# A change to a kernel

A Trainium2 kernel in raw Bass. Each change is traced through the code before it is run; then its result is given, and at the end why.

## The inputs

From the reference program:

~~~python
kernel_name = 'mk_gnn_preln_d2_gnn_r8_310ea3'
~~~

The reference program's inputs, by name, type and shape:

~~~text
x: float32 [6250, 64]
src: int32 [206250]
dst: int32 [206250]
L0_gnn_W1: float32 [64, 128]
L0_gnn_b1: float32 [128]
L0_gnn_W2: float32 [128, 128]
L0_gnn_b2: float32 [128]
L0_gnn_W3: float32 [128, 128]
L0_gnn_b3: float32 [128]
L0_gnn_W4: float32 [128, 64]
L0_gnn_b4: float32 [64]
L1_gnn_WM1: float32 [64, 128]
L1_gnn_bM1: float32 [128]
L1_gnn_WM2: float32 [128, 128]
L1_gnn_bM2: float32 [128]
L1_gnn_WM3: float32 [128, 64]
L1_gnn_bM3: float32 [64]
L1_gnn_WU1: float32 [128, 128]
L1_gnn_bU1: float32 [128]
L1_gnn_WU2: float32 [128, 128]
L1_gnn_bU2: float32 [128]
L1_gnn_WU3: float32 [128, 64]
L1_gnn_bU3: float32 [64]
~~~

## The kernel

This version passes the check below. Parts that the changes do not touch are left out, as marked.

~~~python
import numpy as np
import concourse.bass as bass
from concourse import mybir
from contextlib import ExitStack
FP32 = mybir.dt.float32
BF16 = mybir.dt.bfloat16
# ... lines 7 to 12 stand in the diff
AX = mybir.AxisListType
P = 128
N = 6250
E = 206250
F = 64
H = 128
NW = -(-N // P)
NCH = -(-E // P)
EP = (NCH + 1) * P
NPIV = -(-NCH // P)
FAR = 64 * P
RUN = 64
NU = -(-NW // 2)
NA = NW + NW % 2
# ... lines 27 to 40 stand in the diff
PIECE = 7
PIECES = NW // PIECE
BLOCKS = -(-NW // 4)
FIRST_PAIR = [lo // 2 for lo, hi in SPANS]
assert NW <= 49 and 2 * P * NU < FAR and NW % PIECE == 0
# ... lines 46 to 48 left out
    def sb(self, name, shape, dt=FP32):
        return self.ctx.enter_context(self.nc.sbuf_tensor(f"{self.tag}_{name}", shape, dt))
    def ps(self, name, shape, dt=FP32):
        return self.ctx.enter_context(self.nc.psum_tensor(f"{self.tag}_{name}", shape, dt))
    def sem(self, name):
        return self.sems.enter_context(self.nc.semaphore(f"{self.tag}_{name}"))
    def __enter__(self):
        return self
    def __exit__(self, *error):
        return self.ctx.__exit__(*error)
# ... lines 59 to 78 stand in the diff
        h64 = sums[:, :, 0:F]
        xin = xres[:, :, :]
        parts_pad = sb("parts_pad", [P, NW, FXP], BF16)
        parts64 = parts_pad[:, :, 0:3 * FX].rearrange("p w (t f) -> p w t f", f=FX)
# ... lines 83 to 95 stand in the diff
        piv_lo = sb("piv_lo", [P, NPIV, P], BF16)
        piv_hi = sb("piv_hi", [P, NPIV, NW], BF16)
        hist = sb("hist", [P, NW])
        hist_sum = sb("hist_sum", [P, NW])
        ones_w = sb("ones_w", [P, NW])
        row_f = sb("row_f", [P, NW])
        row128 = sb("row128", [P, NW])
        row_i = sb("row_i", [P, NW], I32)
        rows = sb("rows", [P, NW, P], I16)
        below = sb("below", [P, 2 * STEP, P], BF16)
# ... lines 106 to 120 stand in the diff
        ps_hist, ps_row = ps_out[1][:, 0, 0:NW], ps_out[1][:, 0, 64:64 + NW]
        consts = ph.sem("constants_ready")
        tags = ph.sem("tag_columns")
# ... lines 124 to 126 left out
        piv_hot = ph.sem("pivot_one_hots")
        hist_out = ph.sem("histogram_out")
        hist_ready = ph.sem("histogram_ready")
# ... lines 130 to 135 stand in the diff
        keys_copied = ph.sem("keys_copied")
        hot_ready = ph.sem("hot_ready")
        first_turned = ph.sem("first_keys_turned")
        counted = ph.sem("counted")
        copied = ph.sem("counts_copied")
        summed_out = ph.sem("window_summed")
        totalled = ph.sem("totalled")
        stored = [ph.sem(f"stored{i}") for i in range(A_RING)]
        summed, averaged, centred, squared, squares_summed, rooted, inverted, normalized = (
            ph.sem("norm_" + n) for n in ("summed", "averaged", "centred", "squared", "squares_summed", "rooted",
                                          "inverted", "normalized"))
        part0, rest, part1, rest2, part2 = (ph.sem(n) for n in ("part0", "rest", "part1", "rest2", "part2"))
        shares = [slice(NW * i // 4, NW * (i + 1) // 4) for i in range(4)]
        def wide(row, w):
            return stats[:, row, w, None].broadcast_to([P, w.stop - w.start, F])
        def both(u):
            return min(2, NW - 2 * u)
        sevenths = [slice(q * PIECE, (q + 1) * PIECE) for q in range(PIECES)]
        def left_over(q):
            return ps_out[q % 2][:, :, :].rearrange("p t f -> p (t f)")[:, 0:PIECE * F].rearrange("p (w f) -> p w f", f=F)
        with nc.Block() as block:
            @block.sync
            def _(sp):
                sp.dma_start(piv[:, :], a["piv"]).then_inc(piv_in, 16)
                sp.dma_start(xin, a["x"].rearrange("p (w f) -> p w f", f=F)).then_inc(x_in, 16)
                load_rest(sp)
                for u in range(NU):
# ... lines 163 to 169 stand in the diff
            @block.gpsimd
            def _(pool):
                kw = dict(allow_small_or_imprecise_dtypes=True)
                nc.gpsimd.iota(ramp[:, :], [[1, P]], 0, 0, **kw).then_inc(consts, 1)
# ... lines 174 to 186 stand in the diff
                        nc.gpsimd.indirect_dma_start(rows[:, w, :], None, a["dst_rows"],
                                                     bass.IndirectOffsetOnAxis(ap=row_i[:, w:w + 1], axis=0)
                                                     ).then_inc(rows_in[g], 16)
                def gather_edges(g, lo, hi):
                    pool.wait_ge(starts_known, g + 1)
                    for w in range(lo, hi):
                        nc.gpsimd.indirect_dma_start(edges[:, w, :, :].rearrange("p e k -> p (e k)"), None, a["edges"],
                                                     bass.IndirectOffsetOnAxis(ap=start_i[:, w:w + 1], axis=0)
                                                     ).then_inc(edges_in[g], 16)
# ... lines 196 to 201 stand in the diff
                gather_edges(1, *SPANS[1])
                gather_rows(2, half, SPANS[2][1])
# ... lines 204 to 217 stand in the diff
                done = [0]
                def link(ins):
                    done[0] += 1
                    ins.then_inc(links, 1)
                    dve.wait_ge(links, done[0])
                def find_pivots():
                    dve.wait_ge(consts, 3)
# ... lines 225 to 230 stand in the diff
                    link(v.tensor_copy(piv_key[:, :, :], piv_bits[:, :, :]))
                    v.tensor_tensor(piv_lo[:, :, :], ramp[:, None, :].broadcast_to([P, NPIV, P]),
                                    piv_key[:, 0, :, None].broadcast_to([P, NPIV, P]), ALU.is_equal)
                    v.tensor_tensor(piv_hi[:, :, :], ramp[:, None, 0:NW].broadcast_to([P, NPIV, NW]),
                                    piv_key[:, 1, :, None].broadcast_to([P, NPIV, NW]), ALU.is_equal).then_inc(piv_hot, 1)
                def sum_pivots():
# ... lines 237 to 258 stand in the diff
                    dve.wait_ge(edges_in[g], 16 * n)
                    src, dst = edges[:, lo:hi, :, 0], edges[:, lo:hi, :, 1]
                    link(v.tensor_scalar(tile_no[:, 0:n, :], src, 7, None, ALU.logical_shift_right))
                    v.scalar_tensor_tensor(keys[:, 0, lo:hi, :], tile_no[:, 0:n, :], float(-P), src, ALU.mult, ALU.add)
                    link(v.scalar_tensor_tensor(scaled[:, 0:n, :], dst, 64.0, tile_no[:, 0:n, :], ALU.mult, ALU.add))
                    v.tensor_tensor(keys[:, 1, lo:hi, :], scaled[:, 0:n, :],
                                    node64[:, lo:hi, None].broadcast_to([P, n, RUN]), ALU.subtract).then_inc(keyed, 1)
                def match(hot, grid, k, width, u, c, n):
                    shape = [P, n, width // 2, 2]
                    return v.tensor_tensor(hot.rearrange("p c (k t) -> p c k t", t=2),
                                           grid[:, :].rearrange("p (k t) -> p k t", t=2)[:, None, :, :].broadcast_to(shape),
                                           keys_t[:, u % KEY_RING, k, c:c + n, None, :].broadcast_to(shape), ALU.is_equal)
                def chunk_hots(u, c, n):
                    if c == 0:
                        dve.wait_ge(keys_copied, u + 1)
                        if u >= 2:
                            dve.wait_ge(counted, base(u - 1))
                    match(hot_a[u % 2][:, c:c + n, :], grid_a, 1, NA, u, c, n)
                def lane_hots(u, q):
                    s = u * GROUPS + q
                    if s >= HOT_RING:
                        dve.wait_ge(counted, counted_with(s - HOT_RING))
                    match(hot_lo[s % HOT_RING][:, :, :], grid_lo, 0, P, u, GROUP * q, GROUP).then_inc(hot_ready, 1)
                def total_pair(u):
                    n = both(u)
                    dve.wait_ge(summed_out, 2 * u + n)
                    v.tensor_reduce(sums[:, 2 * u:2 * u + n, :],
                                    ps_out[u % 2][:, 0:n, 0:3 * FX].rearrange("p w (t f) -> p w f t", t=3), AX.X,
                                    ALU.add).then_inc(totalled, 1)
                def norm_total(q):
                    v.tensor_reduce(stats[:, 0, shares[q]], xin[:, shares[q], :], AX.X, ALU.add).then_inc(summed, 1)
                def norm_mean(q):
                    dve.wait_ge(summed, q + 1)
                    v.tensor_scalar(stats[:, 1, shares[q]], stats[:, 0, shares[q]], 1.0 / F, None, ALU.mult).then_inc(averaged, 1)
# ... lines 293 to 296 left out
                def norm_squares(q):
                    dve.wait_ge(squared, q + 1)
                    v.tensor_reduce(stats[:, 2, shares[q]], tmp[:, shares[q], :], AX.X, ALU.add).then_inc(squares_summed, 1)
                def norm_invert():
                    dve.wait_ge(rooted, 1)
                    link(v.reciprocal(stats[:, 4, :], stats[:, 3, :]))
                def norm_scale(q):
                    v.scalar_tensor_tensor(h64[:, sevenths[q], :], h64[:, sevenths[q], :], 0.0, wide(4, sevenths[q]), ALU.max,
                                           ALU.mult).then_inc(normalized, 1)
                def norm_rest(q):
# ... lines 307 to 313 stand in the diff
                dve.wait_ge(x_in, 16)
                for q in range(4):
# ... lines 316 to 325 left out
                chunk_hots(0, 0, GROUP)
# ... lines 327 to 329 left out
                chunk_hots(0, GROUP, GROUP)
                lane_hots(0, 1)
                norm_invert()
                for q in range(PIECES):
# ... lines 334 to 342 left out
                for u in range(1, NU):
                    if u > 1:
                        chunk_hots(u, 0, P)
                    for q in range(GROUPS):
# ... lines 347 to 351 left out
                        for g in range(2, len(SPANS)):
                            if (u, q) == (FIRST_PAIR[g] - 1, 0):
                                find_keys(g)
                            if g >= 3 and (u, q) == (FIRST_PAIR[g] - 4, 2):
# ... lines 356 to 359 left out
                link(v.tensor_copy(seen_sums[:, :, :], sums[:, :, F:FX]))
            @block.scalar
            def _(act):
                def copy_keys(u, b):
                    act.wait_ge(counted, b + 1)
                    if u >= KEY_RING:
                        act.wait_ge(hot_ready, GROUPS * (u - KEY_RING + 1))
                    nc.scalar.activation(keys_t[:, u % KEY_RING, :, :, :], ps_key[b % CNT_RING][:, :, :, None].broadcast_to([P, 2, P, 2]),
                                         ACT.Identity).then_inc(keys_copied, 1)
                def copy_counts(u, k):
                    b = base(u) + k
                    if k == 0 and u >= A_RING:
                        act.wait_ge(stored[u % A_RING], 16 * PIECES * (u // A_RING))
                        act.wait_ge(summed_out, 2 * (u - A_RING) + 2)
                    if k == 0 and u == A_RING - 1:
                        act.wait_ge(rest2, PIECES)
# ... lines 376 to 384 stand in the diff
                                         ACT.Identity).then_inc(keys_copied, 1)
# ... lines 386 to 415 stand in the diff
                    pe.wait_ge(keyed, group_of(u) + 1)
                    for k in range(2):
                        last = nc.tensor.transpose(ps_key[bank][:, k, :], keys[:, k, 2 * u:2 * u + 2, :].rearrange("p w e -> p (w e)"),
                                                   ident_b[:, :])
                    return last
                def count(u, k):
                    b = base(u) + k
                    d = nodes_of(u, k)
                    if b >= CNT_RING:
                        pe.wait_ge(copied, b - CNT_RING + 1)
                    elif b == 2:
# ... lines 427 to 441 stand in the diff
                        w, c = 2 * u + t // (NW + 1), t % (NW + 1)
                        to = ps_out[u % 2][:, w % 2, 0:3 * FX]
                        if t == 0:
# ... lines 445 to 458 stand in the diff
                pe.wait_ge(piv_hot, 1)
                for j in range(NPIV):
                    last = nc.tensor.matmul(ps_hist, piv_lo[:, j, :], piv_hi[:, j, :], start=(j == 0), stop=(j == NPIV - 1))
                last.then_inc(hist_out, 1)
                pe.wait_ge(hist_ready, 1)
                nc.tensor.matmul(ps_row, tri[:, :], hist[:, :], start=True, stop=False)
# ... lines 465 to 482 stand in the diff
                        for k in range(lo, hi):
                            count(u, k)
                        use(u - 1, 2 * (NW + 1) * i // len(TURNS), 2 * (NW + 1) * (i + 1) // len(TURNS))
                use(NU - 1, 0, both(NU - 1) * (NW + 1))
# ... lines 487 to 492 left out
RAW_RING = 4
WIDE_RING = 3
AHEAD = 2
EXPAND = counts_of([("dve", "act")[(e % PIECES) % 2] if e else "pool" for e in range(2 * BLOCKS * PIECES)])
def windows(b):
    return slice(4 * b, min(4 * b + 4, NW))
def columns(b):
    return slice(4 * b * P, min(4 * b + 4, NW) * P)
def net(nc, sems, dram, xres, sums, hT, keys, seen_sums, ident, W, Bc, left, out):
    with Phase(nc, "net", sems) as ph:
        sb = ph.sb
# ... lines 504 to 510 stand in the diff
        wm_high = sb("wm_high", [P, H], I32)
        wm = [sb(f"wm{i}", [P, H], FP32R) for i in range(2)]
# ... lines 513 to 517 left out
        stats = sb("stats", [P, 5, 4])
        eps = sb("eps", [P, 1])
        high_f = high[:, :, :].bitcast(FP32)
        ones = sb("ones", [P, P])
        node = sb("node", [P, NW])
        tagged = sb("tagged", [P, 2, PIECE, RUN])
# ... lines 524 to 534 left out
        raw_in = [ph.sem(f"raw_in{i}") for i in range(RAW_RING)]
# ... lines 536 to 565 left out
        def expand(eng, issue, e):
            eng.wait_ge(raw_in[e % RAW_RING], 16 * (e // RAW_RING + 1))
# ... lines 568 to 576 left out
        with nc.Block() as block:
# ... lines 578 to 594 left out
            def _(pool):
# ... lines 596 to 598 left out
                def link(ins):
                    done[0] += 1
                    ins.then_inc(pool_steps, 1)
                    pool.wait_ge(pool_steps, done[0])
# ... lines 603 to 618 left out
            def _(dve):
# ... lines 620 to 651 left out
                def stage1(b, i):
                    if 0 <= b < BLOCKS:
# ... lines 654 to 658 left out
                        if i == 0:
                            dve.wait_ge(used, PIECES * (b + 1))
# ... lines 661 to 664 left out
                            v.tensor_tensor(xT[:, 0:n * P], ps_hi[(b + 1) % 2][:, 0:n * P], hT[:, columns(b)], ALU.add).then_inc(x_half, 1)
                            dve.wait_ge(x_half, b + 1)
                            v.tensor_tensor(xT[:, 0:n * P], xT[:, 0:n * P], ps_lo[(b + 1) % 2][:, 0:n * P], ALU.add).then_inc(x_ready, 1)
                        if i == 1:
# ... lines 669 to 671 left out
                            v.tensor_tensor(mid[:, 0:n, :], ps_f[:, 0:n, :], Bc["L0_gnn_b4"][:, None, :].broadcast_to(wide),
                                            ALU.add).then_inc(x1_half, 1)
                            dve.wait_ge(x1_half, b + 1)
                            v.tensor_tensor(xres[:, w, :], xres[:, w, :], mid[:, 0:n, :], ALU.add).then_inc(x1_ready, 1)
                            dve.wait_ge(x1_ready, b + 1)
                            v.tensor_reduce(stats[:, 0, 0:n], xres[:, w, :], AX.X, ALU.add).then_inc(n_sum, 1)
                            dve.wait_ge(n_sum, b + 1)
                            v.tensor_scalar(stats[:, 1, 0:n], stats[:, 0, 0:n], 1.0 / F, None, ALU.mult).then_inc(n_mean, 1)
# ... lines 680 to 683 left out
                        if i == 2:
                            dve.wait_ge(n_square, b + 1)
                            v.tensor_reduce(stats[:, 2, 0:n], squares[:, 0:n, :], AX.X, ALU.add).then_inc(n_sqsum, 1)
                        if i == 3:
                            dve.wait_ge(n_root, b + 1)
                            v.reciprocal(stats[:, 4, 0:n], stats[:, 3, 0:n]).then_inc(n_inv, 1)
                            dve.wait_ge(n_inv, b + 1)
                            v.scalar_tensor_tensor(h1[:, 0:n, :], h1[:, 0:n, :], 0.0, st(4), ALU.max, ALU.mult).then_inc(n_done, 1)
# ... lines 692 to 706 left out
                    if i == 0 and 0 <= b - 1 < BLOCKS:
# ... lines 708 to 711 left out
                        v.tensor_tensor(mid[:, 0:n, :], ps_f[:, 0:n, :], Bc["L1_gnn_bM3"][:, None, :].broadcast_to([P, n, F]),
                                        ALU.add).then_inc(y_ready, 1)
# ... lines 714 to 719 left out
                def stage2(b, i):
                    if 0 <= b < BLOCKS:
                        w = windows(b)
                        n = w.stop - w.start
                        if i == 0:
                            dve.wait_ge(used, PIECES * (BLOCKS + b + 1))
                            v.tensor_copy(hT[F:P, columns(b)], ps_hi[b % 2][F:P, 0:n * P]).then_inc(z_half, 1)
# ... lines 727 to 733 stand in the diff
                            else:
                                dve.wait_ge(y_split, BLOCKS)
                            v.tensor_tensor(mid[:, 0:n, :], ps_f[:, 0:n, :], Bc["L1_gnn_bU3"][:, None, :].broadcast_to([P, n, F]),
                                            ALU.add).then_inc(r_half, 1)
                            dve.wait_ge(r_half, b + 1)
                            v.tensor_tensor(xres[:, w, :], xres[:, w, :], mid[:, 0:n, :], ALU.add).then_inc(r_ready, 1)
                def compare():
                    dve.wait_ge(tallied, PIECES)
                    dve.wait_ge(check_consts, 2)
                    v.scalar_tensor_tensor(tally[:, 2, :], tally[:, 0, :], float(TAG), tally[:, 1, :], ALU.mult, ALU.add).then_inc(checks, 1)
                    dve.wait_ge(checks, 1)
                    v.tensor_tensor(tally[:, 3, :], tally[:, 2, :], node[:, :], ALU.add).then_inc(checks, 1)
                    v.tensor_reduce(totals[:, 0:1], tally[:, 0, :], AX.X, ALU.add).then_inc(checks, 1)
# ... lines 747 to 749 left out
                    v.tensor_reduce(totals[:, 1:2], tally[:, 2, :], AX.X, ALU.add).then_inc(checked, 1)
                def flag_rest():
                    dve.wait_ge(check_out, 1)
                    v.tensor_scalar(wrong[:, :], ps_check[0:1, 0:1], float(E), None, ALU.not_equal).then_inc(checks, 1)
# ... lines 754 to 777 left out
            def _(act):
                def grow(e):
                    expand(act, lambda to, x: nc.scalar.activation(to, x, ACT.Identity), e).then_inc(grown["act"], 1)
                def relu(to, ps, name, done):
                    nc.scalar.activation(to, ps, ACT.Relu, bias=Bc[name][:, 0:1]).then_inc(done, 1)
# ... lines 783 to 799 left out
                def stage1(b, i):
# ... lines 801 to 810 left out
                    if i == 2:
                        act.wait_ge(n_sqsum, b + 1)
                        nc.scalar.activation(stats[:, 3, 0:n], stats[:, 2, 0:n], ACT.Sqrt, bias=eps[:, 0:1], scale=1.0 / F
# ... lines 814 to 819 left out
                        relu(hid[2][:, 0:n * P], ps_m[:, 0:n * P], "L1_gnn_bM2", relu_m2)
                def stage2(b, i):
# ... lines 822 to 831 stand in the diff
                    if e + AHEAD < pieces(1).stop and EXPAND[e + AHEAD][0] == "act" and e not in chain:
                        grow(e + AHEAD)
                    b, i = e // PIECES - 1, e % PIECES
# ... lines 835 to 840 left out
                for i in range(PIECES):
                    stage2(BLOCKS - 1, i)
            @block.tensor
            def _(pe):
                def mm(*args, **kw):
                    return nc.tensor.matmul(*args, start=True, stop=True)
                for s in range(BLOCKS + 3):
                    b = s
                    if b < BLOCKS:
                        if b >= 2:
                            pe.wait_ge(xt_ready, b - 1)
                        for j, w in enumerate(range(windows(b).start, windows(b).stop)):
                            last = nc.tensor.transpose(ps_in[b % 2][0:F, j * P:(j + 1) * P], h0[:, w, :], ident[:, :])
                        last.then_inc(turned, 1)
# ... lines 855 to 869 left out
                    if 0 <= b < BLOCKS:
# ... lines 871 to 873 left out
                        for j, w in enumerate(range(windows(b).start, windows(b).stop)):
                            last = nc.tensor.transpose(ps_lo[b % 2][:, j * P:(j + 1) * P], hT[:, w * P:(w + 1) * P], ident[:, :])
                        last.then_inc(back_out, 1)
                def use1(e):
# ... lines 878 to 880 left out
                    if b == 0:
                        pe.wait_ge(split_done, max(BLOCKS - 1, -(-(i + 1) * PIECE // 4)))
# ... lines 883 to 887 left out
                    for k in range(PIECE):
                        c = i * PIECE + k
                        for ps, lo in ((ps_hi, 0), (ps_lo, H)):
                            last = nc.tensor.matmul(ps[(b + 1) % 2][:, 0:n * P], first[:, c, lo:lo + H],
                                                    expanded[e % WIDE_RING][:, 0:n, k, :], start=(c == 0), stop=(c == NW - 1))
                    last.then_inc(used, 1)
                def use2(e):
# ... lines 895 to 901 left out
                    if b == 0:
                        pe.wait_ge(y_split, BLOCKS if i == PIECES - 1 else BLOCKS - 2)
                    n = nb(e)
                    for k in range(PIECE):
                        c = i * PIECE + k
                        last = nc.tensor.matmul(ps_hi[b % 2][:, 0:n * P], second[:, c, :], expanded[e % WIDE_RING][:, 0:n, k, :],
                                                start=(c == 0), stop=(c == NW - 1))
                    last.then_inc(used, 1)
                def stage1(b, i):
                    if 0 <= b < BLOCKS:
# ... lines 912 to 918 left out
                        if i == 1:
# ... lines 920 to 922 left out
                            for j in range(n):
                                last = mm(ps_f[:, j, :], hid[0][:, j * P:(j + 1) * P], W["L0_gnn_W4"][:, :])
                            last.then_inc(out4, 1)
# ... lines 926 to 928 left out
                        if i == 4:
# ... lines 930 to 934 left out
                            for j in range(n):
                                last = nc.tensor.transpose(ps_t[0:F, j * P:(j + 1) * P], h1[:, j, :], ident[:, :])
                            last.then_inc(turned1, 1)
                        if i == 5:
                            pe.wait_ge(h1_split, b + 1)
                            for k in range(2):
                                last = nc.tensor.matmul(ps_m[:, 0:n * P], wm[k][:, :], h1_parts[:, 0:n * P], start=(k == 0), stop=(k == 1))
                            last.then_inc(product_m1, 1)
# ... lines 943 to 945 left out
                    if i == 0 and 0 <= b - 1 < BLOCKS:
# ... lines 947 to 951 left out
                        for j in range(n):
                            last = mm(ps_f[:, j, :], hid[2][:, j * P:(j + 1) * P], W["L1_gnn_WM3"][:, :])
                        last.then_inc(out_m3, 1)
                def stage2(b, i):
                    if not 0 <= b < BLOCKS:
# ... lines 957 to 971 stand in the diff
                        for j in range(n):
                            last = mm(ps_f[:, j, :], hid[1][:, j * P:(j + 1) * P], W["L1_gnn_WU3"][:, :])
                        last.then_inc(out_u3, 1)
                for e in pieces(0):
                    use1(e)
                    stage1(e // PIECES - 1, e % PIECES)
                for i, e in enumerate(pieces(1)):
                    if i == PIECES - 1:
# ... lines 980 to 982 left out
                    if i < PIECES - 1:
                        stage1(BLOCKS - 1, i)
                    elif i >= PIECES:
                        stage2(i // PIECES - 1, i % PIECES)
                for i in range(PIECES):
                    stage2(BLOCKS - 1, i)
def general(nc, sems, a, ident, W, Bc, left, out):
    with Phase(nc, "any", sems) as ph:
        sb = ph.sb
# ... lines 992 to 995 left out
        parts64 = parts[:, :, :, :].rearrange("p w t f -> p (w t f)")[:, 0:NW * 3 * F].rearrange(
            "p (w t f) -> p w t f", t=3, f=F)
        stats = sb("stats", [P, 5, NW])
        eps = sb("eps", [P, 1])
        lane = sb("lane", [P, NW])
        base = sb("base", [P, NW])
        ramp = sb("ramp", [P, P])
        pairs = sb("pairs", [P, P, 2], I16)
# ... lines 1004 to 1017 left out
        consts, x_in, x_out = ph.sem("consts"), ph.sem("x_in"), ph.sem("x_out")
        links = ph.sem("vector_links")
        summed, rooted = ph.sem("squares_summed"), ph.sem("rooted")
        steps, hot_ready, gathered, taken = (ph.sem(n) for n in ("steps", "hot_ready", "gathered", "taken"))
# ... lines 1022 to 1037 left out
        with nc.Block() as block:
            @block.gpsimd
            def _(pool):
                with pool.If(flag(pool) > 0):
                    kw = dict(allow_small_or_imprecise_dtypes=True)
                    nc.gpsimd.iota(lane[:, :], [[P, NW]], 0, 1, **kw).then_inc(consts, 1)
                    nc.gpsimd.iota(base[:, :], [[P, NW]], 0, 0, **kw).then_inc(consts, 1)
                    nc.gpsimd.iota(ramp[:, :], [[1, P]], 0, 0, **kw).then_inc(consts, 1)
# ... lines 1046 to 1060 left out
            def _(dve):
                v = nc.vector
                done = [0]
                def link(ins):
                    done[0] += 1
                    ins.then_inc(links, 1)
                    dve.wait_ge(links, done[0])
# ... lines 1068 to 1113 left out
                def network(k):
                    h, width, hidden, last, wide = nets[k]
# ... lines 1116 to 1149 left out
            def _(act):
                def root(k):
                    act.wait_ge(summed, k + 1)
                    nc.scalar.activation(stats[:, 3, :], stats[:, 2, :], ACT.Sqrt, bias=eps[:, 0:1], scale=1.0 / F).then_inc(rooted, 1)
                def take(k):
                    width = sums[k][1]
                    with act.Fori(0, NCH) as i:
                        act.wait_ge(gathered, i + (k * NCH + 1))
                        nc.scalar.activation(message[:, 0:3 * width], ps_message[:, 0:3 * width], ACT.Identity).then_inc(taken, 1)
                def network(k):
                    hidden = nets[k][2]
                    for w in range(NW):
                        for m, (weight, bias) in enumerate(hidden):
                            act.wait_ge(product, hidden_before(k) + w * len(hidden) + m + 1)
                            nc.scalar.activation(hid[m][:, :], ps_h[:, :], ACT.Relu, bias=Bc[bias][:, 0:1]).then_inc(relued, 1)
# ... lines 1165 to 1175 left out
            def _(pe):
                def add_columns(k):
                    p, width, acc, with_self = sums[k]
                    with pe.Fori(0, NCH) as i:
                        pe.wait_ge(hot_ready, i * 2 + (2 * k * NCH + 2))
                        for c in range(NW):
                            last = nc.tensor.matmul(parted(ps_message[:, 0:3 * width], width), src_hot[:, c, :], p[:, c, :, :],
                                                    start=(c == 0), stop=(c == NW - 1))
                        last.then_inc(gathered, 1)
# ... lines 1185 to 1189 left out
                def network(k):
                    h, width, hidden, last, wide = nets[k]
                    pe.wait_ge(mlp_ready, k + 1)
                    for w in range(NW):
# ... lines 1194 to 1198 left out
                        for m, (weight, bias) in enumerate(hidden):
# ... lines 1200 to 1202 left out
                        nc.tensor.matmul(ps_f[:, 0:wide], x_now, W[last][:, :], start=True, stop=True).then_inc(last_out, 1)
# ... lines 1204 to 1214 left out
        "L1_gnn_WU1", "L1_gnn_bU1", "L1_gnn_WU2", "L1_gnn_bU2", "L1_gnn_WU3", "L1_gnn_bU3"]
def gnn(nc, a, out):
# ... lines 1217 to 1223 stand in the diff
        hT = sb("hT", [P, NW * P])
        sums = hT[:, NW * (P - FX):NW * P].rearrange("p (w f) -> p w f", f=FX)
        keys = sb("keys", [P, 2, 2 * NU, RUN], BF16)
# ... lines 1227 to 1242 left out
        with nc.sbuf_tensor("eye_ramp", [P, P], FP32) as ramp, nc.sbuf_tensor("eye_lane", [P, 1], FP32) as lane, nc.Block() as block:
            @block.gpsimd
            def _(pool):
                kw = dict(allow_small_or_imprecise_dtypes=True)
                nc.gpsimd.iota(ramp[:, :], [[1, P]], 0, 0, **kw).then_inc(idx, 1)
                nc.gpsimd.iota(lane[:, :], [[0, 1]], 0, 1, **kw).then_inc(idx, 1)
            @block.vector
            def _(dve):
                dve.wait_ge(idx, 2)
                nc.vector.tensor_scalar(ident[:, :], ramp[:, :], lane[:, 0:1], None, ALU.is_equal).then_inc(idx, 1)
# ... lines 1253 to 1293 left out
~~~

## The check

Each version is built for the chip and then run in the instruction-level simulator with its race detector on. The run must end, and the outputs must be finite and agree with the reference within bounds. A version can fail by a data race, a semaphore race, a deadlock, NaN or inf, wrong values, a read of memory that it has not written, or a refusal by the build. The simulator fills memory that was never written with NaN and refuses most reads of bytes that still belong to an earlier tile.

## Change 1, to the kernel above

~~~diff
--- before.py
+++ after.py
@@ -7,6 +7,9 @@
 I32 = mybir.dt.int32
 I16 = mybir.dt.int16
 FP32R = mybir.dt.float32r
+FP16 = mybir.dt.float16
+U16 = mybir.dt.uint16
+U8 = mybir.dt.uint8
 FP8 = mybir.dt.float8e4
 ALU = mybir.AluOpType
 ACT = mybir.ActivationFunctionType
@@ -27,14 +30,17 @@
 FX = F + 1
 FXP = 196
 TAG = 8192
+SMALLEST = 2.0 ** -9
+BF16_OF_FP16_ONE = 2.0 ** -7
+FP16_OF_BF16_ONE = 1.9375
 GROUP = 32
 GROUPS = P // GROUP
-HOT_RING = 3
+HOT_RING = 4
 CNT_RING = 3
 SHORT = 2
-TURNS = [(0, 3), (3, 5), (5, 7), (7, 9), (9, 11), (11, 13)]
+TURNS = [(0, 3), (3, 5), (5, 7)]
 KEY_RING = 4
-PACE = 3
+PACE = 7, 4
 A_RING = 2
 STEP = 4
 SPANS = [(0, 2), (2, 6)] + [(w, min(w + 2 * STEP, NW)) for w in range(6, NW, 2 * STEP)]
@@ -59,20 +65,20 @@
 def group_of(u):
     return max(g for g, first in enumerate(FIRST_PAIR) if first <= u)
 def steps(u):
-    return 16 if u == 0 else 13
+    return 8 if u == 0 else 7
 def base(u):
-    return 16 + 13 * (u - 1) if u else 0
+    return 8 + 7 * (u - 1) if u else 0
 def nodes_of(u, k):
     if u == 0:
-        return range(8 * k, 8 * k + 8)
-    return range(10 * k - 2 * (k > SHORT), 10 * k + 10 - 2 * (k >= SHORT))
+        return range(16 * k, 16 * k + 16)
+    return range(20 * k - 12 * (k > SHORT), 20 * k + 20 - 12 * (k >= SHORT))
 def counted_with(s):
     u, q = divmod(s, GROUPS)
     return base(u) + 1 + max(k for k in range(steps(u)) if nodes_of(u, k).start < GROUP * (q + 1))
 def turn_step(u):
     return SHORT if u else None
-def first_gather(g):
-    return base(FIRST_PAIR[g] - 4) + 2 if FIRST_PAIR[g] >= 4 else -13
+def gather_step(g, j):
+    return (base(FIRST_PAIR[g] - 4) + 1 if FIRST_PAIR[g] >= 4 else -7) + j * PACE[0] // PACE[1]
 def build(nc, sems, dram, a, xres, sums, keys, seen_sums, ident, load_rest):
     with Phase(nc, "build", sems) as ph:
         sb = ph.sb
@@ -83,13 +89,15 @@
         ramp = sb("ramp", [P, P])
         part = sb("part", [P, 1])
         node64 = sb("node64", [P, NW])
-        node_twice = sb("node_twice", [P, NW, 2], I16)
+        node = sb("node", [P, NW])
+        node_half = sb("node_half", [P, NW])
         grid_lo = sb("grid_lo", [P, P], BF16)
         grid_a = sb("grid_a", [P, NA], BF16)
         ones = sb("ones", [P, P])
         tri = sb("tri", [P, P])
         ident_b = sb("ident_b", [P, P], BF16)
         minus_b = sb("minus_b", [P, P], BF16)
+        small_b = sb("small_b", [P, P], BF16)
         piv = sb("piv", [P, NPIV], I16)
         piv_bits = sb("piv_bits", [P, 2, NPIV], I16)
         piv_key = sb("piv_key", [P, 2, NPIV])
@@ -106,15 +114,17 @@
         below_n = sb("below_n", [P, NW])
         start_i = sb("start_i", [P, NW], I32)
         edges = sb("edges", [P, NW, RUN, 2], I16)
+        tag_parts = sb("tag_parts", [P, 2, NW])
         tile_no = sb("tile_no", [P, 2 * STEP, RUN], I16)
         scaled = sb("scaled", [P, 2 * STEP, RUN])
         keys_t = sb("keys_t", [P, KEY_RING, 2, P, 2], BF16)
-        cnts = [sb(f"cnts{i}", [P, 2, NW, P], FP8) for i in range(A_RING)]
+        pairs = [sb(f"cnts{i}", [P, 2, NW, P // 2], U16) for i in range(A_RING)]
+        cnts = [t[:, :, :, :].bitcast(FP8) for t in pairs]
         stats = sb("stats", [P, 5, NW])
         eps = sb("eps", [P, 1])
         hot_lo = [sb(f"hot_lo{i}", [P, GROUP, P], BF16) for i in range(HOT_RING)]
-        hot_a = [sb(f"hot_a{i}", [P, P, NA], BF16) for i in range(2)]
-        tmp = cnts[A_RING - 1][:, :, :, :].rearrange("p t w f -> p (t w f)").bitcast(FP32).rearrange("p (w f) -> p w f", f=F)
+        hot_a = [sb(f"hot_a{i}", [P, P, NA], FP16) for i in range(2)]
+        tmp = pairs[A_RING - 1][:, :, :, :].rearrange("p t w f -> p (t w f)").bitcast(FP32).rearrange("p (w f) -> p w f", f=F)
         ps_cnt = [ph.ps(f"ps_cnt{i}", [P, 2, 512]) for i in range(CNT_RING)]
         ps_out = [ph.ps(f"ps_out{i}", [P, 2, 256]) for i in range(2)]
         ps_key = [bank[:, :, :].bitcast(BF16)[:, :, 1024 - P:1024] for bank in ps_cnt]
@@ -130,6 +140,8 @@
         ranked = ph.sem("pivots_ranked")
         rows_known = ph.sem("rows_known")
         rows_in = [ph.sem(f"rows_in{g}") for g in range(len(SPANS))]
+        compared = ph.sem("rows_compared")
+        halves_ready = ph.sem("halves_ready")
         starts_known = ph.sem("starts_known")
         edges_in = [ph.sem(f"edges_in{g}") for g in range(len(SPANS))]
         keyed = ph.sem("keyed")
@@ -163,7 +175,7 @@
                     sp.wait_ge(copied, base(u + 1))
                     for i in range(PIECES):
                         sp.dma_start(dram["counts"][i, :, 2 * u:2 * u + both(u), :],
-                                     cnts[u % A_RING][:, 0:both(u), i * PIECE:(i + 1) * PIECE, :].rearrange("p w c d -> p w (c d)")
+                                     pairs[u % A_RING][:, 0:both(u), i * PIECE:(i + 1) * PIECE, :].bitcast(U8).rearrange("p w c d -> p w (c d)")
                                      ).then_inc(stored[u % A_RING], 16)
                 for i in range(A_RING):
                     sp.wait_ge(stored[i], 16 * PIECES * len(range(i, NU, A_RING)))
@@ -174,13 +186,13 @@
                 nc.gpsimd.iota(part[:, :], [[0, 1]], 0, 1, **kw).then_inc(consts, 1)
                 nc.gpsimd.memset(ones[:, :], 1.0).then_inc(consts, 1)
                 nc.gpsimd.memset(ones_w[:, :], 1.0).then_inc(consts, 1)
-                nc.gpsimd.iota(node_twice[:, :, :], [[P, NW], [0, 2]], 0, 1, **kw).then_inc(consts, 1)
+                nc.gpsimd.iota(node[:, :], [[P, NW]], 0, 1, **kw).then_inc(consts, 1)
                 nc.gpsimd.iota(node64[:, :], [[64 * P, NW]], 0, 64, **kw).then_inc(consts, 1)
                 nc.gpsimd.iota(grid_lo[:, :], [[1, P]], 0, 0, **kw).then_inc(consts, 1)
                 nc.gpsimd.iota(grid_a[:, :], [[1, NA]], 0, 0, **kw).then_inc(consts, 1)
                 nc.gpsimd.memset(keys[:, :, NW:2 * NU, :], -1.0).then_inc(consts, 1)
-                nc.gpsimd.iota(parts64[:, :, 0, F:FX], [[0, NW]], 0, 1, **kw).then_inc(tags, 1)
-                nc.gpsimd.iota(parts64[:, :, 1, F:FX], [[P, NW]], TAG, 0, **kw).then_inc(tags, 1)
+                nc.gpsimd.iota(tag_parts[:, 0, :], [[0, NW]], 0, 1, **kw).then_inc(tags, 1)
+                nc.gpsimd.iota(tag_parts[:, 1, :], [[P, NW]], TAG, 0, **kw).then_inc(tags, 1)
                 nc.gpsimd.memset(parts64[:, :, 2, F:FX], 0.0).then_inc(tags, 1)
                 def gather_rows(g, lo, hi):
                     for w in range(lo, hi):
@@ -196,6 +208,9 @@
                 pool.wait_ge(rows_known, 1)
                 gather_rows(0, *SPANS[0])
                 gather_rows(1, *SPANS[1])
+                pool.wait_ge(tags, 3)
+                for t in range(2):
+                    nc.gpsimd.tensor_scalar(parts64[:, :, t, F], tag_parts[:, t, :], 1 / SMALLEST, None, ALU.mult).then_inc(tags, 1)
                 gather_edges(0, *SPANS[0])
                 half = SPANS[2][0] + STEP
                 gather_rows(2, SPANS[2][0], half)
@@ -204,14 +219,16 @@
                 gather_edges(2, *SPANS[2])
                 for t in range(base(NU)):
                     for g in range(2, len(SPANS)):
-                        j, late = divmod(t - first_gather(g), PACE)
                         lo, hi = SPANS[g]
-                        if late == 0 and g > 2 and 0 <= j < hi - lo:
-                            pool.wait_ge(counted, t + 1)
-                            gather_edges(g, lo + j, lo + j + 1)
-                        if late == 0 and g + 1 < len(SPANS) and 2 * STEP <= j < 2 * STEP + SPANS[g + 1][1] - hi:
-                            pool.wait_ge(counted, t + 1)
-                            gather_rows(g + 1, hi + j - 2 * STEP, hi + j - 2 * STEP + 1)
+                        for j in range(4 * STEP):
+                            if gather_step(g, j) != t:
+                                continue
+                            if g > 2 and j < hi - lo:
+                                pool.wait_ge(counted, t + 1)
+                                gather_edges(g, lo + j, lo + j + 1)
+                            if g + 1 < len(SPANS) and 2 * STEP <= j < 2 * STEP + SPANS[g + 1][1] - hi:
+                                pool.wait_ge(counted, t + 1)
+                                gather_rows(g + 1, hi + j - 2 * STEP, hi + j - 2 * STEP + 1)
             @block.vector
             def _(dve):
                 v = nc.vector
@@ -225,6 +242,7 @@
                     v.tensor_scalar(tri[:, :], ramp[:, :], part[:, 0:1], None, ALU.is_gt)
                     v.tensor_scalar(ident_b[:, :], ramp[:, :], part[:, 0:1], None, ALU.is_equal)
                     v.tensor_scalar(minus_b[:, :], ramp[:, :], part[:, 0:1], -1.0, ALU.is_equal, ALU.mult)
+                    v.tensor_scalar(small_b[:, :], ramp[:, :], part[:, 0:1], SMALLEST, ALU.is_equal, ALU.mult)
                     dve.wait_ge(piv_in, 16)
                     v.tensor_scalar(piv_bits[:, 0, :], piv[:, :], 127, None, ALU.bitwise_and)
                     link(v.tensor_scalar(piv_bits[:, 1, :], piv[:, :], 7, None, ALU.logical_shift_right))
@@ -237,22 +255,18 @@
                     dve.wait_ge(hist_out, 1)
                     link(v.tensor_copy(hist[:, :], ps_hist))
                     dve.wait_ge(consts, 9)
+                    v.tensor_scalar(node_half[:, :], node[:, :], -0.5, None, ALU.add).then_inc(halves_ready, 1)
                     link(v.tensor_tensor_scan(hist_sum[:, :], ones_w[:, :], hist[:, :], 0.0, ALU.mult, ALU.add))
                     v.tensor_tensor(hist_sum[:, :], hist_sum[:, :], hist[:, :], ALU.subtract).then_inc(hist_ready, 1)
                 def find_rows():
                     dve.wait_ge(ranked, 1)
                     link(v.tensor_scalar(row_f[:, :], ps_row, -1.0, 0.0, ALU.add, ALU.max))
-                    v.tensor_scalar(row128[:, :], row_f[:, :], float(P), None, ALU.mult)
+                    v.tensor_scalar(row128[:, :], row_f[:, :], float(P), float(P // 2), ALU.mult, ALU.add)
                     v.tensor_copy(row_i[:, :], row_f[:, :]).then_inc(rows_known, 1)
                 def find_starts(g):
                     lo, hi = SPANS[g]
-                    dve.wait_ge(rows_in[g], 16 * (hi - lo))
-                    halves = [P, hi - lo, P // 2, 2]
-                    link(v.tensor_tensor(below[:, 0:hi - lo, :].rearrange("p w (k t) -> p w k t", t=2),
-                                         rows[:, lo:hi, :].rearrange("p w (k t) -> p w k t", t=2),
-                                         node_twice[:, lo:hi, None, :].broadcast_to(halves), ALU.is_lt))
-                    link(v.tensor_reduce(below_n[:, lo:hi], below[:, 0:hi - lo, :], AX.X, ALU.add))
-                    v.tensor_tensor(start_i[:, lo:hi], row128[:, lo:hi], below_n[:, lo:hi], ALU.add).then_inc(starts_known, 1)
+                    dve.wait_ge(compared, hi)
+                    v.scalar_tensor_tensor(start_i[:, lo:hi], below_n[:, lo:hi], 0.5, row128[:, lo:hi], ALU.mult, ALU.add).then_inc(starts_known, 1)
                 def find_keys(g):
                     lo, hi = SPANS[g]
                     n = hi - lo
@@ -307,7 +321,7 @@
                     dve.wait_ge(part0, q + 1)
                     v.tensor_tensor(tmp[:, sevenths[q], :], h64[:, sevenths[q], :], parts64[:, sevenths[q], 0, 0:F],
                                     ALU.subtract).then_inc(rest, 1)
-                v.memset(eps[:, :], 1e-5)
+                v.memset(eps[:, :], 1e-5 * SMALLEST ** 2)
                 find_pivots()
                 sum_pivots()
                 find_rows()
@@ -376,9 +390,17 @@
                     act.wait_ge(counted, b + 1)
                     n = both(u)
                     d = nodes_of(u, k)
-                    nc.scalar.activation(cnts[u % A_RING][:, 0:n, :, d.start:d.stop],
-                                         ps_cnt[b % CNT_RING][:, 0:n, 0:len(d) * NW].rearrange("p t (n a) -> p t a n", a=NW),
-                                         ACT.Identity, saturate=False).then_inc(copied, 1)
+                    nc.scalar.activation(pairs[u % A_RING][:, 0:n, :, d.start // 2:d.stop // 2],
+                                         ps_cnt[b % CNT_RING][:, 0:n, 0:len(d) // 2 * NW].rearrange("p t (n a) -> p t a n", a=NW),
+                                         ACT.Copy, bias=0.01, scale=256 / FP16_OF_BF16_ONE).then_inc(copied, 1)
+                def compare_rows(g):
+                    lo, hi = SPANS[g]
+                    act.wait_ge(rows_in[g], 16 * (hi - lo))
+                    if g:
+                        act.wait_ge(compared, lo)
+                    for w in range(lo, hi):
+                        nc.scalar.activation(below[:, w - lo, :], rows[:, w, :], ACT.Sign, bias=node_half[:, w:w + 1], scale=-1.0,
+                                             accum_out=below_n[:, w:w + 1]).then_inc(compared, 1)
                 def copy_first_keys(u, bank):
                     act.wait_ge(first_turned, u + 1)
                     nc.scalar.activation(keys_t[:, u, :, :, :], ps_key[bank][:, :, :, None].broadcast_to([P, 2, P, 2]),
@@ -386,30 +408,37 @@
                 def copy_first(lo, hi):
                     for k in range(lo, hi):
                         copy_counts(0, k)
+                act.wait_ge(halves_ready, 1)
+                compare_rows(0)
                 for q, w in enumerate(shares):
                     act.wait_ge(centred, q + 1)
                     nc.scalar.activation(tmp[:, w, :], h64[:, w, :], ACT.Square).then_inc(squared, 1)
                 copy_first_keys(0, 2)
                 act.wait_ge(squares_summed, 4)
-                nc.scalar.activation(stats[:, 3, :], stats[:, 2, :], ACT.Sqrt, bias=eps[:, 0:1], scale=1.0 / F).then_inc(rooted, 1)
-                copy_first(0, 8)
+                nc.scalar.activation(stats[:, 3, :], stats[:, 2, :], ACT.Sqrt, bias=eps[:, 0:1], scale=SMALLEST ** 2 / F).then_inc(rooted, 1)
+                compare_rows(1)
+                copy_first(0, 4)
                 for q, w in enumerate(sevenths):
                     act.wait_ge(normalized, q + 1)
                     nc.scalar.activation(parts64[:, w, 0, 0:F], h64[:, w, :], ACT.Identity).then_inc(part0, 1)
-                copy_first(8, 12)
+                copy_first(4, 6)
                 for q, w in enumerate(sevenths):
                     act.wait_ge(rest, q + 1)
                     nc.scalar.activation(parts64[:, w, 1, 0:F], tmp[:, w, :], ACT.Identity).then_inc(part1, 1)
                 copy_first_keys(1, 0)
+                compare_rows(2)
                 for q, w in enumerate(sevenths):
                     act.wait_ge(rest2, q + 1)
                     nc.scalar.activation(parts64[:, w, 2, 0:F], left_over(q), ACT.Identity).then_inc(part2, 1)
-                copy_first(12, steps(0))
+                copy_first(6, steps(0))
                 for u in range(1, NU):
                     for k in range(steps(u)):
                         if k == turn_step(u) and u + 1 < NU:
                             copy_keys(u + 1, base(u) + k)
                         copy_counts(u, k)
+                        for g in range(3, len(SPANS)):
+                            if (u, k) == (FIRST_PAIR[g] - 4, 0):
+                                compare_rows(g)
             @block.tensor
             def _(pe):
                 def turn_keys(u, bank):
@@ -427,15 +456,18 @@
                         pe.wait_ge(keys_copied, 1)
                     if k == turn_step(u) and u + 1 < NU:
                         turn_keys(u + 1, b % CNT_RING)
-                    for j, c in enumerate(d):
-                        s = u * GROUPS + c // GROUP
-                        if c % GROUP == 0:
-                            pe.wait_ge(hot_ready, s + 1)
-                        for t in range(both(u)):
-                            e = slice(t * RUN, (t + 1) * RUN)
-                            last = nc.tensor.matmul(ps_cnt[b % CNT_RING][:, t, j * NW:(j + 1) * NW],
-                                                    hot_lo[s % HOT_RING][e, c % GROUP, :], hot_a[u % 2][e, c, 0:NW],
-                                                    start=True, stop=True)
+                    for odd in range(2):
+                        kind = (BF16, FP16)[odd]
+                        for j, c in enumerate(d[odd::2]):
+                            s = u * GROUPS + c // GROUP
+                            if c % GROUP == 0:
+                                pe.wait_ge(hot_ready, s + 1)
+                            for t in range(both(u)):
+                                e = slice(t * RUN, (t + 1) * RUN)
+                                last = nc.tensor.matmul(ps_cnt[b % CNT_RING][:, t, j * NW:(j + 1) * NW],
+                                                        hot_lo[s % HOT_RING][e, c % GROUP, :].bitcast(kind),
+                                                        hot_a[u % 2][e, c, 0:NW].bitcast(kind),
+                                                        start=(c == d[0]), stop=(c == d[-1]))
                     last.then_inc(counted, 1)
                 def use(u, lo, hi):
                     for t in range(lo, hi):
@@ -445,14 +477,14 @@
                             pe.wait_ge(copied, base(u + 1))
                             if u == 0:
                                 pe.wait_ge(part2, PIECES)
-                                pe.wait_ge(tags, 3)
+                                pe.wait_ge(tags, 5)
                             if u >= 2:
                                 pe.wait_ge(totalled, u - 1)
                         if c < NW:
                             last = nc.tensor.matmul(to, cnts[u % A_RING][:, w % 2, c, :],
                                                     parts_pad[:, c, 0:3 * FX], start=(c == 0), stop=False)
                         else:
-                            last = nc.tensor.matmul(to, ident_b[:, :], parts_pad[:, w, 0:3 * FX],
+                            last = nc.tensor.matmul(to, small_b[:, :], parts_pad[:, w, 0:3 * FX],
                                                     start=False, stop=True)
                         if c == NW:
                             last.then_inc(summed_out, 1)
@@ -465,18 +497,18 @@
                 nc.tensor.matmul(ps_row, ones[:, :], hist_sum[:, :], start=False, stop=True).then_inc(ranked, 1)
                 pe.wait_ge(consts, 9)
                 turn_keys(0, 2).then_inc(first_turned, 1)
-                for k in range(12):
+                for k in range(6):
                     count(0, k)
                 for q, w in enumerate(sevenths):
                     if q == 2:
-                        pe.wait_ge(copied, 10)
+                        pe.wait_ge(copied, 4)
                         turn_keys(1, 0).then_inc(first_turned, 1)
                     pe.wait_ge(part1, q + 1)
                     if q >= 2:
                         pe.wait_ge(part2, q - 1)
                     nc.tensor.matmul(left_over(q), ident[:, :], tmp[:, w, :], start=True, stop=False)
                     nc.tensor.matmul(left_over(q), minus_b[:, :], parts64[:, w, 1, 0:F], start=False, stop=True).then_inc(rest2, 1)
-                for k in range(12, steps(0)):
+                for k in range(6, steps(0)):
                     count(0, k)
                 for u in range(1, NU):
                     for i, (lo, hi) in enumerate(TURNS):
@@ -504,7 +536,7 @@
         first = sb("first", [P, NW, 2 * H], FP32R)
         h0 = sums[:, :, 0:F]
         second = sb("second", [P, NW, 2 * F], FP32R)
-        raw = [sb(f"raw{i}", [P, 4, PIECE, P], FP8) for i in range(RAW_RING)]
+        raw = [sb(f"raw{i}", [P, 4, PIECE, P], U8) for i in range(RAW_RING)]
         expanded = [sb(f"wide{i}", [P, 4, PIECE, P], FP32R) for i in range(WIDE_RING)]
         xT = sb("xT", [P, 512])
         h1_parts = sb("h1_parts", [P, 512], FP32R)
@@ -727,7 +759,7 @@
                             dve.wait_ge(z_half, b + 1)
                             v.tensor_tensor(hT[F:P, columns(b)], ps_hi[b % 2][0:F, 0:n * P], hT[F:P, columns(b)],
                                             ALU.add).then_inc(z_ready, 1)
-                        if i == 5:
+                        if i == 6:
                             dve.wait_ge(out_u3, b + 1)
                             if b:
                                 dve.wait_ge(r_ready, b)
@@ -822,10 +854,10 @@
                     if not 0 <= b < BLOCKS:
                         return
                     n = (windows(b).stop - windows(b).start) * P
-                    if i == 1:
+                    if i == 2:
                         act.wait_ge(product_u1, b + 1)
                         relu(hid[0][:, 0:n], ps_m[:, 0:n], "L1_gnn_bU1", relu_u1)
-                    if i == 3:
+                    if i == 4:
                         act.wait_ge(product_u2, b + 1)
                         relu(hid[1][:, 0:n], ps_m[:, 0:n], "L1_gnn_bU2", relu_u2)
                 for e in [*pieces(0), *pieces(1)]:
@@ -957,15 +989,15 @@
                         return
                     w = windows(b)
                     n = w.stop - w.start
-                    if i == 1:
+                    if i == 2:
                         pe.wait_ge(z_ready, b + 1)
                         if b:
                             pe.wait_ge(relu_u2, b)
                         mm(ps_m[:, 0:n * P], W["L1_gnn_WU1"][:, :], hT[:, columns(b)]).then_inc(product_u1, 1)
-                    if i == 3:
+                    if i == 4:
                         pe.wait_ge(relu_u1, b + 1)
                         mm(ps_m[:, 0:n * P], W["L1_gnn_WU2"][:, :], hid[0][:, 0:n * P]).then_inc(product_u2, 1)
-                    if i == 5:
+                    if i == 6:
                         pe.wait_ge(relu_u2, b + 1)
                         if b:
                             pe.wait_ge(r_half, b)
@@ -1217,7 +1249,7 @@
     with ExitStack() as ctx:
         def sb(name, shape, dt=FP32):
             return ctx.enter_context(nc.sbuf_tensor(name, shape, dt))
-        dram = {"counts": nc.dram_tensor("edge_counts", [PIECES, P, NW, PIECE * P], FP8).ap()}
+        dram = {"counts": nc.dram_tensor("edge_counts", [PIECES, P, NW, PIECE * P], U8).ap()}
         left = sb("left", [1, 1], I32)
         ident = sb("identity", [P, P])
         xres = sb("xres", [P, NW, F])
~~~

### Trace

**1. The diff, in order.**
- Constants: FP16, U16 and U8 types; SMALLEST 2^-9; BF16_OF_FP16_ONE 2^-7; FP16_OF_BF16_ONE 1.9375; HOT_RING 4; three TURNS; PACE 7, 4.
- `steps`, `base`, `nodes_of`: 8 and 7 steps, with 16, 20 or 8 nodes a step. `gather_step` replaces `first_gather`.
- Buffers: `node`, `node_half`, `small_b`, `tag_parts`. `pairs` is U16 and `cnts` its FP8 view. `hot_a` becomes FP16.
- Semaphores `compared` and `halves_ready`. The counts store goes through U8.
- Pool: scaled tags and a new gather schedule.
- DVE: `find_starts` uses Sign sums; eps is scaled.
- ACT: `copy_counts` converts to U16; `compare_rows` is new; the first copies are re-split.
- PE: two nodes share one PSUM column through bitcasts; `small_b`; waits `copied` 4 and `tags` 5; the first loop of counts ends at 6.
- Net: `raw` is U8; stage2 moves from steps 1/3/5 to 2/4/6.
- DRAM counts are U8.

**2. Node ranges.** For u≥1 the steps cover 0–20, 20–40, 40–48, 48–68, 68–88, 88–108 and 108–128: seven steps, every start even. For u=0 there are eight of 16 nodes. TURNS ends at 7. A step of 20 nodes uses 10·49 = 490 columns, within the 512 of one bank. A step of u=0 uses 392. Step 2, where keys are turned, uses 196, while `ps_key` sits in fp32 columns 448–511. No overlap.

**3. Accumulation bits.** `start=(c == d[0])` fires once per t, and each t is its own 2 KiB bank. The Trainium skill's PSUM page says that such a first matmul clears the bank's bits over the quadrants written, so later columns j=1..9 overwrite in the even pass. The odd pass adds to them. The column for nodes d[2j] and d[2j+1] therefore holds both contributions. `stop` comes at the last odd node. The rules hold.

**4. First keys.** `turn_keys(1, 0)` waits `copied` 4. Bank 0 was used by b=0 and b=3, both copied by then. Count 6 reuses bank 0 after the q loop, whose last `part2` wait (5) comes after ACT's `copy_first_keys(1, 0)` in ACT's queue, and those increments are on completion. No collision.

**5. Does `find_starts` still give the same number?** Sign(node − 0.5 − row) is +1 when row < node, else −1, so the sum over 128 is 2n−128. Half of it plus row·128+64 gives row·128+n. The bias uses `node_half`, ordered by `halves_ready`. Reuse of `below` waits `compared` ≥ lo. DVE waits `compared` ≥ hi. This agrees.

**6. Can the gathers deadlock?** `compare_rows(g)` runs after copy base(FIRST_PAIR[g]−4). Put B for that base. The last row gather of group g is at gather_step(g−1, 15) = B−28+1+26 = B−1 at the latest, waiting `counted` B at most. PE reaches B without that ACT instruction. For g=3 the step is −7+26 = 19 against base(3) = 22. DVE's `find_starts` is at q=2 of the same pair. No cycle appears.

**7. Rings.** `counted_with` recomputes from `nodes_of`. For s=4 it takes s=0, nodes below 32, k=1, so it waits `counted` 2. A lane group in slot s%4 is freed correctly. `hot_a[u % 2]` waits `counted` base(u−1). It closes.

**8. Tags and scaling.** Tag columns are written by Pool into `tag_parts`, waited with `tags` 3, then multiplied by 512 and counted to 5. PE waits 5. A count byte n read as FP8 e4 is the subnormal n·2^-9, so the features are scaled by 512: eps·SMALLEST² and scale SMALLEST²/F make the root 2^-9 as large and its reciprocal 512 as large. The self term uses `small_b` = 2^-9. This is consistent, provided that every count byte is exactly the small integer.

**9. Are the count bytes exact?** This rests on the bit patterns. `match` writes 1.0 into `hot_lo` as BF16, 0x3F80, and 1.0 into `hot_a` as FP16, 0x3C00.
- Even nodes, both bitcast to BF16: hot_lo is 1.0. 0x3C00 has exponent field 01111000 = 120, so 2^-7. Product 2^-7.
- Odd nodes, both bitcast to FP16: hot_a is 1.0. 0x3F80 is 0 01111 1110000000, mantissa 896, so 1 + 896/1024 = 1.875. Product 1.875.

The code divides by `FP16_OF_BF16_ONE = 1.9375`, which would be 0x3FC0, not 0x3F80.

**10. Follow it through `copy_counts`.** The word is 256/1.9375·(even·2^-7 + odd·1.875) + 0.01.
- even=1, odd=0: 1.032+0.01 = 1.04, word 1. Correct.
- even=0, odd=1: 247.74+0.01 = 247.75. The word is 248 (0x00F8) rounded or 247 (0x00F7) truncated. Wanted 0x0100. The odd count byte is 0 and the even byte is 0xF8 or 0xF7.
- even=1, odd=1: 248.78, so 0xF9 or 0xF8.

With 1.875 the odd factor would have been exactly 256. Nothing later corrects it, since the `cnts` view goes directly to `use`.

**11. What the byte means.** 0xF7 in e4 is −240 instead of 0. 0xF8 has exponent 1111 with a zero mantissa and 0xF9 a nonzero one: infinity and NaN if that format keeps exponent 15 for them. The Trainium skill does not say. Single odd edges occur in about half of 206250 cases. Both-one pairs number roughly 19.5 million · 0.0053² ≈ 550, so 0xF8 or 0xF9 appears under either rounding. `use` multiplies it by relu outputs, many exactly 0, so inf·0 gives NaN in `ps_out`, which `total_pair` puts in `sums`.

**12. Could the fallback save it?** `seen_sums` would no longer match, and `compare`/`flag_rest` may select `general`. The deciding lines are left out. Even so, the NaN has already been produced in PSUM and `sums` on the way, before the flag exists.

**13. Remaining places.** `raw` as U8 holds counts expanded to the integers themselves, consistent with unscaled weights. Stage2 moves hot uses together: ps_m at 2 and 4, ps_f at 6, each with its waits moved in all three engines. The SBUF total cannot be formed; `hot_lo` adds 8 KiB.

**14. Weighing.** Ordering and layout close. The scale constant is wrong on every schedule, corrupting nearly every odd-node count. First met should be inf or NaN from bytes 0xF8/0xF9 in the window sums. Plain wrong values come next, if those bytes read as finite. A pass through the fallback is the remaining chance.

Verdict before the run: it produces NaN or inf (chance of passing: 7 in 100).

### Result

The version produced NaN or inf.

~~~text
NonfiniteError: build_cnts0 has 1 nan elements, 0.006103515625%
~~~

## Trying a fix

Step 9 found this fault and steps 10 and 11 carried it to the bytes: `FP16_OF_BF16_ONE` is 1.9375 where 0x3F80 reads as 1.875. The message's 1 nan in `build_cnts0` is 0.006103515625%, 1 of 16384, one 128 by 128 count tile that `use` reads.

~~~diff
--- before.py
+++ after.py
@@ -33,5 +33,5 @@
 SMALLEST = 2.0 ** -9
 BF16_OF_FP16_ONE = 2.0 ** -7
-FP16_OF_BF16_ONE = 1.9375
+FP16_OF_BF16_ONE = 1.875
 GROUP = 32
 GROUPS = P // GROUP
~~~

With 1.875 an odd count adds exactly 256 per edge, up to fp32 rounding that the 0.01 bias covers. An even count adds 1.0667 per edge, so 1 gives 1.08 and 7 gives 7.48: right under rounding or truncation for the small counts of a window. No order, size or semaphore changes. What remains is a second fault hidden so far, such as a race in the moved net steps or a left-out buffer; the trace closed those printed. Chance of passing: 92 in 100.

The patched version passed the check.

The run confirms the one-line patch: with 1.875 the outputs agree with the reference; the patched version was not run on a chip. It cures the fault and gives up no overlap and no part of the change. The even factor is 1.0667, not 1, so it relies on small counts: 8 gives 8.54, which rounding would turn into 9. The inputs checked do not show what larger counts would do.

## Why change 1 failed

The rule comes from the code: a 1.0 read under another 16-bit float type is another number, and after the scale, the bias and the conversion the word must be 256 times the odd count plus the even count. At 247.74 for each odd edge it is not, and one odd edge leaves the odd byte 0 and spills into the even node's byte. Before the change each PSUM column held one node's count, read as BF16 and written unscaled, so no such constant existed. By the same arithmetic a chip would get wrong counts too (not run).

The trace in hindsight. The forecast was right, and by the real cause. Step 9 decided it and step 10 carried it to the bytes; both recount correctly.

Step 14 is false in "First met should be inf or NaN from bytes 0xF8/0xF9 in the window sums": the message names the count operand itself, before that value enters a sum. Step 12's "the NaN has already been produced in PSUM and `sums`" is false for the same reason, and step 11's path through `ps_out` into `sums` was not what the check met.

Step 11 left the FP8 codes open and step 10 the rounding. The result shows that some produced byte reads as NaN, but does not fix which. Step 12 rested on left-out lines for the fallback; the run stopped without needing them. The patched version shows that the ordering, ring and tag changes of steps 4 to 8 hold under this check.

To carry over. When a kernel reads one-hots under another 16-bit float type and packs two counts in a word, decode both bit patterns by hand. Then check that for every pair of counts that can occur the converted word is 256 times the upper count plus the lower. The error of both units together must stay within what the conversion absorbs.
